# Deeper ring of combine buffers and a longer add lag in the final expert-combine phase

A Trainium2 kernel in raw Bass, reviewed for correctness before it was run.

## The reference

~~~python
import numpy as np
import jax
import jax.numpy as jnp
def _softmax(x, axis=-1):
    return jax.nn.softmax(x, axis=axis)
def _gelu(x):
    return jax.nn.gelu(x, approximate=True)
def _silu(x):
    return jax.nn.silu(x)
def _sigmoid(x):
    return jax.nn.sigmoid(x)
def _layernorm(x, axis=-1, eps=1e-05):
    m = jnp.mean(x, axis=axis, keepdims=True)
    v = jnp.var(x, axis=axis, keepdims=True)
    return (x - m) / jnp.sqrt(v + eps)
def _scatter_add(tgt, idx, src, axis=0):
    return tgt.at[idx].add(src)
def _segment_sum(src, seg, n):
    return jax.ops.segment_sum(src, seg, n)
kernel_name = 'mk_seq_postln_d1_jaxref_r4_fa05a4'
def setup_inputs(seed: int=0):
    np.random.seed(seed)
    _w = jnp.asarray
    def _L0_attn_setup():
        import jax, jax.numpy as jnp
        import numpy as np
        D_MODEL = 256
        NHEAD = 16
        HEAD_DIM = D_MODEL // NHEAD
        def _rope(x, sin, cos):
            half = x.shape[-1] // 2
            x1, x2 = (x[..., :half], x[..., half:])
            rotated = jnp.concatenate([-x2, x1], axis=-1)
            return x * cos + rotated * sin
        key = jax.random.key(seed)
        ks = jax.random.split(key, 9)
        s = 0.02
        x = jax.random.normal(ks[0], (2, 512, D_MODEL), dtype=jnp.float32)
        Wq = jax.random.normal(ks[1], (D_MODEL, D_MODEL), dtype=jnp.float32) * s
        bq = jnp.zeros((D_MODEL,), jnp.float32)
        Wk = jax.random.normal(ks[2], (D_MODEL, D_MODEL), dtype=jnp.float32) * s
        bk = jnp.zeros((D_MODEL,), jnp.float32)
        Wv = jax.random.normal(ks[3], (D_MODEL, D_MODEL), dtype=jnp.float32) * s
        bv = jnp.zeros((D_MODEL,), jnp.float32)
        Wo = jax.random.normal(ks[4], (D_MODEL, D_MODEL), dtype=jnp.float32) * s
        bo = jnp.zeros((D_MODEL,), jnp.float32)
        return {'x': x, 'Wq': Wq, 'bq': bq, 'Wk': Wk, 'bk': bk, 'Wv': Wv, 'bv': bv, 'Wo': Wo, 'bo': bo}
    _L0_attn_in = _L0_attn_setup()
    def _L0_ffn_setup():
        import jax, jax.numpy as jnp
        from jax import lax
        import numpy as np
        D_MODEL = 256
        HIDDEN = 128
        N_EXPERTS = 32
        TOP_K = 2
        B, S = (1, 1024)
        def _moe_group(x2, router_w, wg, wu, wd, top_k):
            T = x2.shape[0]
            n_experts = router_w.shape[1]
            logits = x2 @ router_w
            scores = jax.nn.softmax(logits, axis=-1)
            expert_weights, expert_indices = lax.top_k(scores, top_k)
            flat_e = expert_indices.reshape(-1)
            flat_w = expert_weights.reshape(-1)
            flat_t = jnp.repeat(jnp.arange(T), top_k)
            order = jnp.argsort(flat_e)
            tok = flat_t[order]
            xs = x2[tok]
            group_sizes = jnp.bincount(flat_e, length=n_experts).astype(jnp.int32)
            gate = lax.ragged_dot(xs, wg, group_sizes)
            up = lax.ragged_dot(xs, wu, group_sizes)
            ys = lax.ragged_dot(jax.nn.silu(gate) * up, wd, group_sizes)
            ys = ys * flat_w[order][:, None]
            return jnp.zeros_like(x2).at[tok].add(ys)
        key = jax.random.key(seed)
        ks = jax.random.split(key, 9)
        w = lambda k, shape: jax.random.normal(k, shape, dtype=jnp.float32) * 0.02
        return {'x': jax.random.normal(ks[0], (B, S, D_MODEL), dtype=jnp.float32), 'router_w0': w(ks[1], (D_MODEL, N_EXPERTS)), 'wg0': w(ks[2], (N_EXPERTS, D_MODEL, HIDDEN)), 'wu0': w(ks[3], (N_EXPERTS, D_MODEL, HIDDEN)), 'wd0': w(ks[4], (N_EXPERTS, HIDDEN, D_MODEL)), 'router_w1': w(ks[5], (D_MODEL, N_EXPERTS)), 'wg1': w(ks[6], (N_EXPERTS, D_MODEL, HIDDEN)), 'wu1': w(ks[7], (N_EXPERTS, D_MODEL, HIDDEN)), 'wd1': w(ks[8], (N_EXPERTS, HIDDEN, D_MODEL))}
    _L0_ffn_in = _L0_ffn_setup()
    _d = {'L0_attn_x': _L0_attn_in['x'], 'L0_attn_Wq': _L0_attn_in['Wq'], 'L0_attn_bq': _L0_attn_in['bq'], 'L0_attn_Wk': _L0_attn_in['Wk'], 'L0_attn_bk': _L0_attn_in['bk'], 'L0_attn_Wv': _L0_attn_in['Wv'], 'L0_attn_bv': _L0_attn_in['bv'], 'L0_attn_Wo': _L0_attn_in['Wo'], 'L0_attn_bo': _L0_attn_in['bo'], 'L0_ffn_router_w0': _L0_ffn_in['router_w0'], 'L0_ffn_wg0': _L0_ffn_in['wg0'], 'L0_ffn_wu0': _L0_ffn_in['wu0'], 'L0_ffn_wd0': _L0_ffn_in['wd0'], 'L0_ffn_router_w1': _L0_ffn_in['router_w1'], 'L0_ffn_wg1': _L0_ffn_in['wg1'], 'L0_ffn_wu1': _L0_ffn_in['wu1'], 'L0_ffn_wd1': _L0_ffn_in['wd1']}
    _x0 = _d['L0_attn_x']
    _d['L0_attn_x'] = jax.random.normal(jax.random.fold_in(jax.random.key(seed), 1), (8, 1024, 256), dtype=_x0.dtype)
    del _x0
    return _d
def reference(L0_attn_x, L0_attn_Wq, L0_attn_bq, L0_attn_Wk, L0_attn_bk, L0_attn_Wv, L0_attn_bv, L0_attn_Wo, L0_attn_bo, L0_ffn_router_w0, L0_ffn_wg0, L0_ffn_wu0, L0_ffn_wd0, L0_ffn_router_w1, L0_ffn_wg1, L0_ffn_wu1, L0_ffn_wd1):
    def _L0_attn_ref(x, Wq, bq, Wk, bk, Wv, bv, Wo, bo):
        import jax, jax.numpy as jnp
        import numpy as np
        D_MODEL = 256
        NHEAD = 16
        HEAD_DIM = D_MODEL // NHEAD
        def _rope(x, sin, cos):
            half = x.shape[-1] // 2
            x1, x2 = (x[..., :half], x[..., half:])
            rotated = jnp.concatenate([-x2, x1], axis=-1)
            return x * cos + rotated * sin
        B, L, D = x.shape
        H, Dh = (NHEAD, HEAD_DIM)
        q = (x @ Wq.T + bq).reshape(B, L, H, Dh)
        k = (x @ Wk.T + bk).reshape(B, L, H, Dh)
        v = (x @ Wv.T + bv).reshape(B, L, H, Dh)
        inv_freq = 1.0 / 10000.0 ** (jnp.arange(0, Dh, 2, dtype=jnp.float32) / Dh)
        t = jnp.arange(L, dtype=jnp.float32)
        freqs = jnp.einsum('i,j->ij', t, inv_freq)
        emb = jnp.concatenate([freqs, freqs], axis=-1)
        cos = jnp.cos(emb)[None, :, None, :]
        sin = jnp.sin(emb)[None, :, None, :]
        q = _rope(q, sin, cos)
        k = _rope(k, sin, cos)
        scores = jnp.einsum('bqhd,bkhd->bhqk', q, k) / jnp.sqrt(jnp.float32(Dh))
        attn = jax.nn.softmax(scores, axis=-1)
        out = jnp.einsum('bhqk,bkhd->bqhd', attn, v).reshape(B, L, D)
        return out @ Wo.T + bo
    def _L0_ffn_ref(x, router_w0, wg0, wu0, wd0, router_w1, wg1, wu1, wd1):
        import jax, jax.numpy as jnp
        from jax import lax
        import numpy as np
        D_MODEL = 256
        HIDDEN = 128
        N_EXPERTS = 32
        TOP_K = 2
        B, S = (1, 1024)
        def _moe_group(x2, router_w, wg, wu, wd, top_k):
            T = x2.shape[0]
            n_experts = router_w.shape[1]
            logits = x2 @ router_w
            scores = jax.nn.softmax(logits, axis=-1)
            expert_weights, expert_indices = lax.top_k(scores, top_k)
            flat_e = expert_indices.reshape(-1)
            flat_w = expert_weights.reshape(-1)
            flat_t = jnp.repeat(jnp.arange(T), top_k)
            order = jnp.argsort(flat_e)
            tok = flat_t[order]
            xs = x2[tok]
            group_sizes = jnp.bincount(flat_e, length=n_experts).astype(jnp.int32)
            gate = lax.ragged_dot(xs, wg, group_sizes)
            up = lax.ragged_dot(xs, wu, group_sizes)
            ys = lax.ragged_dot(jax.nn.silu(gate) * up, wd, group_sizes)
            ys = ys * flat_w[order][:, None]
            return jnp.zeros_like(x2).at[tok].add(ys)
        b, s, d = x.shape
        x2 = x.reshape(-1, d)
        out0 = _moe_group(x2, router_w0, wg0, wu0, wd0, TOP_K)
        out1 = _moe_group(x2, router_w1, wg1, wu1, wd1, TOP_K)
        out = (out0 * TOP_K + out1 * TOP_K) / (TOP_K + TOP_K)
        return out.reshape(b, s, d)
    x = L0_attn_x
    x = _layernorm(x + _L0_attn_ref(x, L0_attn_Wq, L0_attn_bq, L0_attn_Wk, L0_attn_bk, L0_attn_Wv, L0_attn_bv, L0_attn_Wo, L0_attn_bo), axis=-1)
    x = _layernorm(x + _L0_ffn_ref(x, L0_ffn_router_w0, L0_ffn_wg0, L0_ffn_wu0, L0_ffn_wd0, L0_ffn_router_w1, L0_ffn_wg1, L0_ffn_wu1, L0_ffn_wd1), axis=-1)
    return x
_drawn_inputs = setup_inputs
def setup_inputs(seed=0):
    import zlib
    import numpy as np
    out = dict(_drawn_inputs(seed))
    spreads = {'L0_attn_bq': (0.0, 0.8),
     'L0_attn_bk': (0.0, 0.8),
     'L0_attn_bv': (0.0, 0.1),
     'L0_attn_bo': (0.0, 0.1)}
    factors = {'L0_attn_Wq': 8.0,
     'L0_attn_Wk': 8.0,
     'L0_attn_Wv': 8.0,
     'L0_ffn_router_w0': 8.0,
     'L0_ffn_wg0': 8.0,
     'L0_ffn_wu0': 8.0,
     'L0_ffn_wd0': 8.0,
     'L0_ffn_router_w1': 8.0,
     'L0_ffn_wg1': 8.0,
     'L0_ffn_wu1': 8.0,
     'L0_ffn_wd1': 8.0}
    for name, (base, spread) in spreads.items():
        noise = np.random.default_rng([zlib.crc32(name.encode()), seed]).standard_normal(out[name].shape)
        drawn = base * np.exp(spread * noise) if base else spread * noise
        out[name] = jnp.asarray(drawn.astype(out[name].dtype))
    for name, factor in factors.items():
        out[name] = (out[name] * factor).astype(out[name].dtype)
    return out
~~~

## The kernel before

This version passed the check below.

Parts that the change does not touch are left out, as marked.

~~~python
import numpy as np
import math
import concourse.bass as bass
from concourse import mybir
from contextlib import ExitStack
F32, BF16, I32, U32 = mybir.dt.float32, mybir.dt.bfloat16, mybir.dt.int32, mybir.dt.uint32
F32R = mybir.dt.float32r
ALU, ACT, AX = mybir.AluOpType, mybir.ActivationFunctionType, mybir.AxisListType
P = 128
L, D, H, DH = 1024, 256, 16, 16
DC = D // P
G = 4
HALF = 512
KC = L // P
UPB = H // G
STEPS = (L // HALF) * KC
SPB = UPB * STEPS
LEAD = STEPS + 6
NPART, NTERM = 2, 3
Q_RUNS, K_RUNS = ((0, 0, 1), (1, 0, 2)), ((0, 0, 2), (2, 0, 1))
ROWS = NTERM * DH
XROWS = ROWS + NPART
SIDE = P // 2
PAIRS_U = G // 2
STACK_DMAS = 2 * (len(Q_RUNS) + len(K_RUNS))
FIRST_STACK_DMAS = 2 * NTERM * G
FIRST_X, FIRST_Y = 16 * 3, 16 * 2
NSTK = 3
NBR, NAR, NPR = 3, 2, 3
VW = DH + 1
PV_LAG = 2
TOP12 = -4096
EPS = 1e-5
NE, HID, NG, TOPK = 32, 128, 2, 2
RSQRT_SEED = 0x5F3759DF
def n_tiles(tokens):
    return (tokens * TOPK + NE * (P - 1)) // P
def n_early(tokens):
    return -(-((tokens - L) * TOPK - NE * (P - 1)) // P)
def n_covered(b):
    return ((b + 1) * L * TOPK + NE * (P - 1)) // P
def const_layout(nb):
    at, out = 0, {}
    for name, width in (("ident", P), ("iota", max(n_tiles(nb * L), nb * NE)), ("scan", KC), ("pid", 1), ("spots", TOPK)):
        out[name] = (at, width)
        at += width
    return out, at
SBUF_FROM, SBUF_TO = 16512, 229344
WCHUNK = 8
def paced(steps):
    due = [next(steps, None)]
    def run(n):
        while due[0] is not None and due[0] <= n:
            due[0] = next(steps, None)
    return run
def schedule(nb):
    b_jobs, a_jobs = {}, {}
    put = lambda jobs, t, *job: jobs.setdefault(t, []).append(job)
    for b in range(nb):
        start, end = SPB * b, SPB * (b + 1)
        for u in range(UPB):
            put(b_jobs, start + STEPS * u - 4, "M", UPB * b + u)
        for c, at in enumerate((start - 56, start - 24)):
            for q in range(QUARTERS):
                put(b_jobs, at + q, "Q", b, c, q)
                put(b_jobs, at + QUARTERS + q, "K", b, c, q)
        for i in range(KC):
            put(b_jobs, start - 7 + i, "V", b, i)
        if b == nb - 1:
            continue
        at = chain_at(nb, b)
        for i in range(KC):
            put(a_jobs, at["O"] + i, "O", b, i)
        for i in range(KC // 2):
            put(b_jobs, at["T"] + i // at["rate"], "T", b, i)
            put(a_jobs, at["L"] + i // at["rate"], "L", b, i)
        put(a_jobs, at["R"], "R", b)
    put(a_jobs, chain_at(nb, nb - 2)["E"], "E")
    return b_jobs, a_jobs
def chain_at(nb, b):
    end = SPB * (b + 1)
    if b < nb - 2:
        at = dict(O=22, norm=23, scale=38, T=48, L=50, x1=48, top2=55, exp=67, route=68, choose=69, marks=72, R=75, ranks=76,
                  rank_sums=77, choices=81)
        rate = 1
    else:
        at = dict(O=22, norm=23, scale=38, T=40, L=41, x1=40, top2=43, exp=45, route=46, choose=46, marks=47, R=48, ranks=49,
                  rank_sums=50, choices=52, table=53, E=55)
        rate = 2
    return dict({name: end + t for name, t in at.items()}, rate=rate)
def list_at(nb, b, t):
    if b < nb - 3:
        return SPB * (b + 2) + (27 if t < KC - 2 else 38) + LISTS * t, 1
    if b == nb - 3:
        return SPB * (b + 2) + 23 + LISTS * t // 2, 2
    return SPB * (b + 1) + 54 + t, 2
BLANK = 4
ROW = D + 1
NSET = 5
SPILL = 3 * P
LISTS = NG * TOPK
QUARTERS = 4
QUARTER = L // QUARTERS
HEADS, LONE_HEADS = (0, 2, 1, 3), (0, 1, 2, 3)
MAX_STEPS, NORM_STEPS, TOP_STEPS, ROUTE_STEPS, RANK_STEPS = 2, 2 * KC + 13, 2 * KC * NG + 2, 8, 11
SPLIT_STEPS = 8
SPILL_STEPS = 5
LAST_RANK_STEPS = 13
NXG, NXT, NY, NBK = 8, 3, 6, 4
NSP = 2 * NY
DEN_AT, NORM_AT, O_AT, SCALE_AT, T_AT, L_AT, TOP_AT, R_AT = 2, 10, 15, 26, 27, 31, 36, 44
OWNER_AT, LIST_AT, MARK_AT, STAGE_AT, W1_AT = (58, 68), (51, 84), 41, 33, 84
FIRST_AT, LAST_AT, ADD_LAG = 9, 7, 4
AHEAD = 8
NGU, HT_LAG, DOWN_LAG = 3, 2, 3
TWO_Y = OWNER_AT[1] + 4
def home(nb):
    return nb * L - 2 * P
def region(nb):
    return P + home(nb)
def list_rows(nb):
    return NE * region(nb) + 2 * SPILL
def scatter_rows(pool, source, g, kk, index, dram):
    return pool.indirect_dma_start(dram["rows"][g], bass.IndirectOffsetOnAxis(ap=index, axis=0), source, None)
def program(nc, nb, dram, cols, width):
    b_jobs, a_jobs = schedule(nb)
    n_steps = SPB * nb
    first = min(b_jobs)
    steps_end = n_steps + PV_LAG
    n_units = UPB * nb
    n_blank = NG * NE // BLANK
    heads_of = lambda t: HEADS if t + LEAD < n_steps else LONE_HEADS
    tokens = nb * L
    TT = nb * KC
    NT = n_tiles(tokens)
    N = NG * NT
    EARLY = n_early(tokens)
    b_no, a_no, nb_all, na_all = {}, {}, 0, 0
    for t in range(first, steps_end):
        if 0 <= t < n_steps:
            for j in heads_of(t):
                b_no[("S", t, j)] = nb_all
                nb_all += 1
        for job in b_jobs.get(t, []):
            b_no[job] = nb_all
            nb_all += 1
        if 0 <= t + LEAD < n_steps:
            a_no[("A", t + LEAD)] = na_all
            na_all += 2
        for job in a_jobs.get(t, []):
            a_no[job] = na_all
            na_all += 1
        if t + LEAD == n_steps - 1:
            b_lone, a_lone = nb_all, na_all
    with ExitStack() as ctx:
        ps = lambda name, shape: ctx.enter_context(nc.psum_tensor(name, shape, F32))
        sem = lambda name: ctx.enter_context(nc.semaphore(name))
        class Region:
            def __init__(self, at, end):
                self.at, self.end = at, end
            def tensor(self, name, shape, dt=F32):
                t = nc.alloc_sbuf_tensor_at(name + "_sb", shape, dt, offset=self.at)
                self.at += -(-math.prod(shape[1:]) * (2 if dt == BF16 else 4) // 32) * 32
                assert self.at <= self.end, (name, self.at, self.end)
                return t
        kept = Region(SBUF_FROM, SBUF_TO)
        sb = kept.tensor
        keep = {
            "rank": sb("rank", [P, TOPK, NG, 2 * KC]),
            "expert": sb("expert", [P, TOPK, NG, 2 * KC]),
            "listed": sb("listed", [P, TOPK, NG, 2 * KC], I32),
            "weight": sb("weight", [P, TOPK, NG, nb * KC]),
            "spill": sb("spill", [P, NG, NE]),
            "counts": sb("counts", [P, nb + 1, NG, NE]),
            "consts": sb("consts", [P, width]),
            "place": sb("place", [P, TOPK, nb * KC], I32),
        }
        early_row = sb("early_row", [2, P], I32)
        WGU, WD, WE = NE * DC * 2 * HID, D, NE // WCHUNK
        w0_at = kept.at
        w1_at = w0_at + 4 * (WGU + (NE + WE) * WD) + 576
        t_at = w1_at + 4 * WGU
        w0 = Region(w0_at, w1_at)
        sb = w0.tensor
        x_t = sb("x_t", [P, DC, L])
        w_q, w_k, w_v = (sb(n, [P, DC, D]) for n in ("w_q", "w_k", "w_v"))
        trig = sb("trig", [P, 2, L])
        feat_qk = sb("feat_qk", [P, 2, L])
        feat = [feat_qk[:, i, :] for i in range(2)]
        swapped_tile = sb("swapped", [P, L])
        parts = [sb(f"parts_{n}", [P, NPART, L]) for n in "qk"]
        q_stack, k_stack = [None] * NSTK, [None] * NSTK
        q_stack[2], k_stack[2] = sb("q_stack2", [P, PAIRS_U, L]), sb("k_stack2", [P, PAIRS_U, L])
        w_o = sb("w_o", [P, DC, D])
        assert w0.at == w0_at + 4 * (WGU + WE * WD)
        q_stack[0], k_stack[0] = sb("q_stack0", [P, PAIRS_U, L]), sb("k_stack0", [P, PAIRS_U, L])
        o_feat, v_sb = [None] * 2, [None] * 2
        o_feat[0] = sb("o_feat0", [P, DC, L])
        v_sb[0] = sb("v_sb0", [P, KC * H * VW + DH])
        w1 = Region(w1_at, t_at)
        sb = w1.tensor
        q_stack[1], k_stack[1] = sb("q_stack1", [P, PAIRS_U, L]), sb("k_stack1", [P, PAIRS_U, L])
        o_feat_at = w1.at
        o_feat[1] = sb("o_feat1", [P, DC, L])
        o_den = sb("o_den", [P, DC, L])
        y = sb("y", [P, KC, D])
        v_sb[1] = sb("v_sb1", [P, KC * H * VW + DH])
        logits = sb("logits", [P, KC * NG, NE])
        shifted = sb("shifted", [P, KC * NG * NE + KC * NG])
        top_val = sb("top_val", [P, KC * NG, 8])
        top_idx = sb("top_idx", [P, KC * NG, 8], U32)
        hot = [sb(f"hot{i}", [P, NG, KC, NE], BF16) for i in range(TOPK)]
        totals_at = w1.at
        totals, incl = (sb(n, [P, NG * NE * KC]) for n in ("totals", "incl"))
        den = sb("den", [P, H * L // P])
        denom = sb("denom", [P, KC * NG])
        stats, mean_var = sb("stats", [P, KC, 6]), sb("mean_var", [P, KC, 2])
        rstd, half_var, newton, shift = (sb(n, [P, KC]) for n in ("rstd", "half_var", "newton", "shift"))
        spilling = sb("spilling", [P, NG])
        tri_bf, ones_bf = (sb(n, [P, P], BF16) for n in ("tri_bf", "ones_bf"))
        router = sb("router", [P, DC, NG * NE])
        scan_bf = sb("scan_bf", [P, NG * NE * KC], BF16)
        maxima = [sb(f"maxima{i}", [P, 2, PAIRS_U * KC]) for i in range(2)]
        max_parts = sb("max_parts", [P, 2, NPART, PAIRS_U * KC])
        max_rows = sb("max_rows", [G * KC * NPART, P])
        attn = Region(t_at, SBUF_TO)
        sb = attn.tensor
        x_rows = [sb(f"x_rows{i}", [P, ROW]) for i in range(2)]
        tiles_at = attn.at
        probs = [sb(f"probs{i}", [P, G, HALF]) for i in range(NPR)]
        o_raw = sb("o_raw", [P, 2, HALF])
        stage = [sb(f"stage{i}", [P, TOPK, ROW]) for i in range(2)]
        bo_row = sb("bo_row", [P, D])
# ... lines 234 to 281 left out
        last_use = lambda b: max(slot for slot, which, t in uses if which and t // KC == b)
        scale_at = lambda b: last_use(b) + ADD_LAG + 5
        out_at = lambda b: scale_at(b) + KC // 2 + 1
        con = lambda name: consts[:, cols[name][0]:cols[name][0] + cols[name][1]]
# ... lines 286 to 906 left out
                yield 6
                vec.wait_ge(s_route, at + 1)
                vec.reciprocal(denom[:, :], denom[:, :]).then_inc(s_route, 1)
                yield 1
            def marks(b):
                half = slice(b % 2 * KC, (b % 2 + 1) * KC)
                vec.wait_ge(s_route, ROUTE_STEPS * b + 6)
                for kk in range(TOPK):
                    vec.tensor_tensor(hot[kk][:, :, :, :],
                                      con("iota")[:, 0:NE].unsqueeze(1).unsqueeze(1).to_broadcast([P, NG, KC, NE]),
                                      keep["expert"][:, kk, :, half].unsqueeze(3).to_broadcast([P, NG, KC, NE]),
                                      ALU.is_equal).then_inc(s_route, 1)
                    yield 6
            def ranks(b):
                at = RANK_STEPS * b
                vec.wait_ge(s_rank, at + 1)
                vec.wait_ge(s_adrain, a_no[("R", b)] + 1)
                vec.tensor_tensor_scan(incl[:, :], scan_bf[:, :], totals[:, :], 0.0, ALU.mult, ALU.add).then_inc(s_rank, 1)
                yield 6
            def early_table():
                vec.wait_ge(s_rank, RANK_STEPS * (nb - 1))
                for _ in owner_table(vec, 0, True):
                    yield 1
            def ranks_of_choices(b):
                at = RANK_STEPS * b
                half = slice(b % 2 * KC, (b % 2 + 1) * KC)
                rr = rank_of[:, :].rearrange("p (g t e) -> p g t e", g=NG, t=KC)
                ii = incl[:, :].rearrange("p (g t e) -> p g t e", g=NG, t=KC)
                vec.wait_ge(s_rank, at + 8)
                vec.tensor_reduce(keep["rank"][:, 0, :, half], ii, AX.X, ALU.add).then_inc(s_rank, 1)
                yield 6
                vec.tensor_reduce(keep["rank"][:, 1, :, half], rr, AX.X, ALU.add).then_inc(s_rank, 1)
                yield 6
                vec.wait_ge(s_rank, at + 10)
                if b >= 2:
                    for i in range(2):
                        vec.wait_ge(s_list[i], 16 * LISTS * KC // 2 * (b - 1))
                vec.scalar_tensor_tensor(listed[:, :, :, half], keep["expert"][:, :, :, half], float(region(nb)),
                                         keep["rank"][:, :, :, half], ALU.mult, ALU.add).then_inc(s_rank, 1)
                yield 1
            chores = [(STEPS * u - 6, 0, split_max(u)) for u in range(n_units)]
            for b in range(nb):
                for c in range(DC):
                    if b or c:
                        chores += [(k_step(b, c) + 8, 0, split_upper(b, c, 0)), (k_step(b, c) + 11, 0, split_upper(b, c, 1))]
                end = SPB * (b + 1)
                if b < nb - 1:
                    at = chain_at(nb, b)
                    chores += [(end + 5, 1, recip(b)), (at["norm"], 2, norm(b)), (at["top2"], 3, top2(b)), (at["route"], 4, route(b)),
                               (at["marks"], 4, marks(b)), (at["ranks"], 5, ranks(b)), (at["choices"], 6, ranks_of_choices(b))]
            chores.append((chain_at(nb, nb - 2)["table"], 7, early_table()))
            def between(t):
                room = 4 if 0 <= t + LEAD < n_steps else 1 << 30
                while True:
                    ready = [x for x in chores if x[0] <= t and (room > 0 or x[1] == 0)]
                    if not ready:
                        break
                    chore = min(ready, key=lambda x: (x[1] != 0, x[0]))
                    cost = next(chore[2], None)
                    if cost is None:
                        chores.remove(chore)
                    else:
                        room -= cost
            vec.wait_ge(s_par, 16 * 7)
            vec.memset(keep["counts"][:, 0, :, :], float(P)).then_inc(s_set, 1)
            for kk in range(TOPK):
                vec.tensor_scalar(keep["place"][:, kk, :], con("iota")[:, 0:nb * KC], float(TOPK * P), con("spots")[:, kk:kk + 1],
                                  ALU.mult, ALU.add).then_inc(s_set, 1)
            vec.tensor_copy(tri_bf[:, :], tri).then_inc(s_set, 1)
            vec.tensor_copy(scan_bf[:, :].rearrange("p (n t) -> p n t", t=KC),
                            con("scan").unsqueeze(1).to_broadcast([P, NG * NE, KC])).then_inc(s_set, 1)
            vec.wait_ge(s_set, NSET)
            for which in range(2):
                rotate(vec, 0, 0, which)
                upper(vec, 0, 0, which)
            for which in range(2):
                lower(vec, 0, 0, which)
            for t in range(first, steps_end):
                ta = t + LEAD
                if 0 <= ta < n_steps:
                    u, i = divmod(ta, STEPS)
                    if i == 0 and u >= 2:
                        vec.wait_ge(s_max, MAX_STEPS * (u - 1))
                    for k in range(2):
                        src = arrived()
                        vec.tensor_reduce(maxima[u % 2][:, 1 - k, i:i + 1], src[:, :, :].rearrange("p a q -> p (a q)"), AX.X,
                                          ALU.max).then_inc(s_adrain, 1)
                between(t)
                for name, *args in a_jobs.get(t, []):
                    if name == "O":
                        add_heads(*args)
                    elif name == "L":
                        take_logits(*args)
                    elif name == "R":
                        take_counts(*args)
                    else:
                        take_early()
            assert not [x for x in chores if next(x[2], None) is not None]
        tiles = Region(tiles_at, SBUF_TO)
        sb = tiles.tensor
        x_rows += [sb(f"x_rows{i}", [P, ROW]) for i in range(2, NXG)]
        x_cols = [sb(f"x_cols{i}", [P, DC, P]) for i in range(NXT)]
        gate = [sb(f"gate{i}", [P, HID]) for i in range(NGU)]
        hidden = [sb(f"hidden{i}", [P, HID]) for i in range(NGU)]
        hidden_t = [sb(f"hidden_t{i}", [P, P]) for i in range(2)]
        y_rows = [sb(f"y_rows{i}", [P, D]) for i in range(NY)]
        back = [sb(f"back{i}", [P, TOPK, ROW]) for i in range(NBK)]
        more = Region(o_feat_at, o_feat_at + 16 * L)
        back += [more.tensor(f"back{i}", [P, TOPK, ROW]) for i in range(NBK, 2 * NBK)]
        spare = sb("spare", [P, 2, NG, P])
        owner_row = [sb(f"owner_row{g}", [4, P], I32) for g in range(NG)]
        spot = [sb(f"spot{i}", [P, 1], I32) for i in range(NSP)]
        stats2, mean_var2 = sb("stats2", [P, 2, KC, 6]), sb("mean_var2", [P, 2, KC, 2])
        rstd2, half_var2, newton2, shift2 = (sb(n, [P, 2, KC]) for n in ("rstd2", "half_var2", "newton2", "shift2"))
        weights0, weights1 = Region(w0_at, w1_at), Region(w1_at, t_at)
        w_gu = [weights0.tensor("w_gu0", [P, WGU]), weights1.tensor("w_gu1", [P, WGU])]
        w_d = weights0.tensor("w_d", [P, (NE + WE) * WD])
        down_at = lambda g: (WE if g == 0 else 0) * WD
        acc = w_gu[0][:, :].rearrange("p (t d) -> p t d", d=D)
        pair_of = lambda x: x.rearrange("p (k d) -> p k d", k=TOPK)
        ring = [b[:, :, 0:D] for b in back[0:NBK]] + [pair_of(w_d[:, (NE * WD + i * TOPK * D):(NE * WD + (i + 1) * TOPK * D)]) for i in range(2)]
        at_end = [pair_of(w_gu[1][:, i * TOPK * D:(i + 1) * TOPK * D]) for i in range(KC)]
        cut_room = Region(w1_at, w1_at + 16 * L)
        ones = cut_room.tensor("ones", [P, P])
        cuts_in = [cut_room.tensor(f"cuts_in{h}", [P, P]) for h in range(2)]
        spare_at = cut_room.tensor("spare_at", [P, 2])
        def table_room(room, S, halves):
            return dict(whole=room("whole", [P, S], I32), bounds=room("bounds", [P, NE + S]), ones=room("table_ones", [P, S]),
                        width=room("width", [P, S]), ends=room("ends", [P, S]), off=room("off", [P, S]),
                        below=room("below", [P, halves, S]), picked=room("picked", [P, halves, S]),
                        **{name: room("table_" + name, [P, halves, NE]) for name in ("mine", "part")},
                        **{name: room("table_" + name, [P, halves]) for name in ("ids", "seg", "base", "first", "held", "moved")})
        early_room = Region(totals_at, totals_at + 16 * HALF)
        early_owner = early_room.tensor("early_owner", [P, 2])
        early_table_room = table_room(lambda name, *x: early_room.tensor("early_" + name, *x), NE, 1)
        table_of_all = table_room(cut_room.tensor, nb * NE, 2)
        owner_of = [cut_room.tensor(f"owner{g}", [P, 2, 2]) for g in range(NG)]
        again_of = [cut_room.tensor(f"again{g}", [P, 2]) for g in range(NG)]
        table_steps = [0]
        def owner_table(vec, g, early):
            S, halves = (NE, 1) if early else ((2 * NE, 2) if g == 0 else (nb * NE, 2))
            k = early_table_room if early else table_of_all
            whole, ones_s, width, ends, off = (k[x][:, 0:S] for x in ("whole", "ones", "width", "ends", "off"))
            bounds = k["bounds"]
            below, picked = (k[x][:, :, 0:S] for x in ("below", "picked"))
            ids, seg, base, first, held, moved = (k[x][:, :] for x in ("ids", "seg", "base", "first", "held", "moved"))
            part = k["part"][:, :, :]
            each = lambda x, n: x.unsqueeze(1).to_broadcast([P, halves, n])
            of_tile = lambda x, n: x.unsqueeze(2).to_broadcast([P, halves, n])
            expert = early_owner[:, 0:1] if early else owner_of[g][:, 0, :]
            row = early_owner[:, 1:2] if early else owner_of[g][:, 1, :]
            def step(ins):
                ins.then_inc(s_table, 1)
                table_steps[0] += 1
                vec.wait_ge(s_table, table_steps[0])
            step(vec.memset(ones_s, 1.0))
            yield
            step(vec.memset(bounds[:, 0:NE], 0.0))
            yield
            if g == 0:
                step(vec.tensor_scalar(whole[:, 0:NE], keep["counts"][:, nb - 1, 0, :], float(P), float(-P), ALU.max, ALU.add))
                if not early:
                    step(vec.tensor_scalar(whole[:, NE:S], keep["counts"][:, nb, 0, :], float(P), -1.0, ALU.max, ALU.add))
            else:
                step(vec.tensor_scalar(whole.rearrange("p (b e) -> p b e", e=NE), keep["counts"][:, 1:nb + 1, 1, :], float(P + 1), -1.0,
                                       ALU.max, ALU.add))
            yield
            step(vec.tensor_scalar(whole, whole, 7, None, ALU.arith_shift_right))
            yield
            step(vec.tensor_copy(bounds[:, NE:NE + S], whole))
            yield
            step(vec.tensor_tensor(width, bounds[:, NE:NE + S], bounds[:, 0:S], ALU.subtract))
            yield
            step(vec.tensor_tensor_scan(ends, ones_s, width, 0.0, ALU.mult, ALU.add))
            yield
            step(vec.tensor_tensor(off, ends, bounds[:, NE:NE + S], ALU.subtract))
            yield
            for h in range(halves):
                step(vec.tensor_scalar(ids[:, h:h + 1], con("pid"), float(h * P), None, ALU.add))
            yield
            step(vec.tensor_tensor(below, each(ends, S), of_tile(ids, S), ALU.is_le))
            yield
            step(vec.tensor_reduce(seg, below, AX.X, ALU.add))
            yield
            step(vec.tensor_scalar(seg, seg, float(S - 1), None, ALU.min))
            yield
            step(vec.tensor_tensor(below, each(con("iota")[:, 0:S], S), of_tile(seg, S), ALU.is_equal))
            yield
            step(vec.tensor_tensor(picked, below, each(off, S), ALU.mult))
            yield
            step(vec.tensor_reduce(base, picked, AX.X, ALU.add))
            yield
            if S == NE:
                mine = below
            else:
                mine = k["mine"][:, :, :]
                step(vec.tensor_reduce(mine, below.rearrange("p h (b e) -> p h e b", e=NE), AX.X, ALU.add))
                yield
            step(vec.tensor_tensor(part, mine, each(con("iota")[:, 0:NE], NE), ALU.mult))
            yield
            step(vec.tensor_reduce(expert, part, AX.X, ALU.add))
            yield
            step(vec.tensor_tensor(first, ids, base, ALU.subtract))
            yield
            step(vec.tensor_scalar(first, first, float(P), float(2 * P), ALU.mult, ALU.add))
            yield
            if not early:
                step(vec.tensor_tensor(part, mine, each(keep["counts"][:, nb, g, :], NE), ALU.mult))
                yield
                step(vec.tensor_reduce(held, part, AX.X, ALU.add))
                yield
                step(vec.tensor_tensor(part, mine, each(keep["spill"][:, g, :], NE), ALU.mult))
                yield
                step(vec.tensor_reduce(moved, part, AX.X, ALU.add))
                yield
                step(vec.tensor_tensor(held, first, held, ALU.min))
                yield
                step(vec.scalar_tensor_tensor(moved, held, float(region(nb)), moved, ALU.is_gt, ALU.mult))
                yield
                step(vec.tensor_tensor(again_of[g][:, :], first, held, ALU.subtract))
                yield
                step(vec.tensor_tensor(first, held, moved, ALU.add))
                yield
            step(vec.scalar_tensor_tensor(row, expert, float(region(nb)), first, ALU.mult, ALU.add))
            yield
            vec.tensor_scalar(row, row, float(-P), None, ALU.add).then_inc(s_owner if early else s_cuts, 1)
            yield
        ps_x = [ps_a[0][:, i, :].rearrange("p (c q) -> p c q", q=P) for i in range(2)]
        ps_g = [ps_a[1][:, 0, :], ps_a[1][:, 1, :], ps_b[2]]
        ps_h, ps_y, ps_id = ps_b[0], [ps_b[1], ps_o], ps_o
        y_bank = lambda m: ps_y[m % 2 if m >= TWO_Y else 0]
        c_no, c_jobs = {}, {}
        for job, slot in ([(("O", i), O_AT + i) for i in range(KC)] + [(("T", i), T_AT + i) for i in range(KC // 2)]
                          + [(("L", i), L_AT + i) for i in range(KC // 2)] + [(("R", i), R_AT + i) for i in range(2)]
                          + [((name, g), OWNER_AT[g] + i) for g in range(NG) for i, name in ((0, "W"), (2, "C"))]):
            assert slot not in c_jobs and slot >= max(c_jobs, default=0)
            c_no[job] = len(c_no)
            c_jobs[slot] = job
        assert OWNER_AT[0] + 2 < EARLY - NXG
        uses = []
        for t in range(TT):
            b, i = divmod(t, KC)
            uses.append((NT + FIRST_AT + 2 * t, 0, t))
            uses.append((NT + n_covered(b) + LAST_AT + (2 if b < nb - 2 else 1) * i, 1, t))
        uses.sort()
        use_no = {(which, t): n for n, (_, which, t) in enumerate(uses)}
        assert all(use_no[0, t] < use_no[1, t] for t in range(TT))
        in_ring = [n for n, (_, which, t) in enumerate(uses) if not (which and t >= TT - KC)]
        place_of = {n: i for i, n in enumerate(in_ring)}
        s_use = [sem(f"ring_in{i}") for i in range(len(ring))]
        s_end = [sem(f"end_in{i}") for i in range(KC)]
        use_full = {}
        full = [0] * len(ring)
        for n in in_ring:
            full[place_of[n] % len(ring)] += 16 * (1 if uses[n][1] else 2)
            use_full[n] = full[place_of[n] % len(ring)]
        s_w0, s_d0 = sem("w_gu0_in"), sem("w_d0_in")
        s_w1, s_d1 = [sem(f"w_gu1_in{c}") for c in range(WCHUNK)], [sem(f"w_d1_in{c}") for c in range(WCHUNK)]
# ... lines 1165 to 1169 left out
        s_placed = [sem(f"y_placed{i}") for i in range(NY)]
        s_again, s_remarked = [sem(f"stage_again{i}") for i in range(2 * NBK)], sem("stage_remarked")
        s_listed = [sem(f"stage_listed{i}") for i in range(2 * NBK)]
        s_cfill, s_cdrain = sem("chain_filled"), sem("chain_drained")
        s_add, s_norm2, s_stat = sem("row_added"), sem("norm2_step"), sem("row_statistics")
        s_scales, s_fin, s_out = sem("scales_ready"), sem("normalised"), sem("out_written")
        SLOTS = out_at(nb - 1) + 1
        HT_FROM = NT + FIRST_AT
        last_order = [*range(NBK, KC), *range(NBK)]
        relist = [(1, nb - 2, t) for t in range(KC)] + [(g, nb - 1, t) for g in range(NG) for t in last_order]
        staged_at = [t if b == nb - 1 else t % NBK for _, b, t in relist]
        use_of_place = [staged_at[:m + 1].count(staged_at[m]) for m in range(len(relist))]
        def attention_over(eng):
# ... lines 1183 to 1190 left out
        def load_down(sp, g, c):
            at = down_at(g) + c * WE * WD
            sp.dma_start(w_d[:, at:at + WE * WD],
                         dram[f"w_d{g}"][:, c * WE:(c + 1) * WE].rearrange("p e d -> p (e d)")).then_inc(s_d1[c] if g else s_d0, 16)
        def placed(eng, n):
            eng.wait_ge(s_placed[n % NY], 16 * (n // NY + 1))
# ... lines 1197 to 1235 left out
        def finish_sync(sp):
            def load_stage(m):
                g, b, t = relist[m]
                n, i = b * KC + t, staged_at[m]
                if use_of_place[m] > 1:
                    sp.wait_ge(s_listed[i], 16 * TOPK * (use_of_place[m] - 1))
                sp.dma_start(back[i][:, :, 0:D], dram["x1"][n * P:(n + 1) * P, :].unsqueeze(1).to_broadcast([P, TOPK, D])
                             ).then_inc(s_again[i], 16)
            def chain():
# ... lines 1245 to 1268 left out
            def weights():
                for i, c in enumerate((0, 1, 4, 5, 6, 7, 2, 3)):
# ... lines 1271 to 1274 left out
                    if c == 2:
                        all_listed(sp, 3 * KC - NBK)
                    load_gate_up(sp, 1, c)
                for c in range(1, WCHUNK):
# ... lines 1279 to 1282 left out
            def combined():
                for n, (slot, which, t) in enumerate(uses):
# ... lines 1285 to 1295 left out
                    if n in place_of:
                        r = place_of[n] % len(ring)
                        if place_of[n] >= len(ring):
                            sp.wait_ge(s_add, TOPK * (in_ring[place_of[n] - len(ring)] + 1))
                        if which == 0:
                            sp.dma_start(acc[:, t, :], dram["x1"][t * P:(t + 1) * P, :]).then_inc(s_use[r], 16)
                        sp.dma_start(ring[r], rows).then_inc(s_use[r], 16)
                    else:
                        if t % KC == 0:
# ... lines 1305 to 1319 left out
        def finish_gpsimd(pool):
# ... lines 1321 to 1325 left out
            def mark(m):
                g, b, t = relist[m]
                n, i = b * KC + t, staged_at[m]
                pool.wait_ge(s_again[i], 16 * use_of_place[m])
                pool.tensor_copy(back[i][:, :, D:ROW].bitcast(I32), keep["place"][:, :, n:n + 1]).then_inc(s_remarked, 1)
            def scatter(m, kk):
                g, b, t = relist[m]
                half, i = b % 2 * KC + t, staged_at[m]
                scatter_rows(pool, back[i][:, kk, :], g, kk, listed[:, kk, g, half:half + 1], dram).then_inc(s_listed[i], 16)
            def listing():
                for m in range(KC):
# ... lines 1337 to 1430 left out
        def finish_tensor(pe):
# ... lines 1432 to 1460 left out
            def down(n, e):
# ... lines 1462 to 1469 left out
                elif n > 0:
                    pe.wait_ge(s_yr, n if n <= TWO_Y else n - 1)
                pe.matmul(y_bank(n)[:, 0:D], hidden_t[n % 2][:, :], w_d[:, bass.ds(e * D + down_at(g), D)],
                          start=True, stop=True).then_inc(s_down, 1)
            def project_out(i):
# ... lines 1475 to 1539 left out
        def finish_vector(vec):
# ... lines 1541 to 1737 left out
            def combined():
                for n, (slot, which, t) in enumerate(uses):
                    yield slot + ADD_LAG
                    if n in place_of:
                        r = place_of[n] % len(ring)
                        rows = ring[r]
                        vec.wait_ge(s_use[r], use_full[n])
                    else:
# ... lines 1746 to 1839 left out
def host_arrays(inp, nb):
# ... lines 1841 to 1858 left out
    for g in range(NG):
        out[f"w_gu{g}"] = np.ascontiguousarray(np.stack([by_chunk(inp[f"ffn_wg{g}"]), by_chunk(inp[f"ffn_wu{g}"])], axis=3))
        out[f"w_d{g}"] = np.ascontiguousarray(inp[f"ffn_wd{g}"].transpose(1, 0, 2))
    return out
def build(nc, nb, a):
# ... lines 1864 to 1866 left out
    dram["parts"] = nc.dram_tensor("parts_dram", [nb * DC, 2, NPART, P, L], F32, kind="Internal").ap()
    dram["den"] = nc.dram_tensor("den_dram", [nb, H, L], F32, kind="Internal").ap()
    dram["inv"] = nc.dram_tensor("inv_dram", [nb, H, L], F32, kind="Internal").ap()
    dram["x1"] = nc.dram_tensor("x1_dram", [tokens, D], F32, kind="Internal").ap()
    dram["rows"] = [nc.dram_tensor(f"rows_dram{g}", [list_rows(nb), ROW], F32, kind="Internal").ap() for g in range(NG)]
    dram["y"] = [nc.dram_tensor(f"y_dram{g}", [tokens * TOPK + n_tiles(tokens) * P, D], F32, kind="Internal").ap() for g in range(NG)]
    program(nc, nb, dram, cols, width)
def kernel(**inputs):
# ... lines 1875 to 1879 left out
    args = {name: nc.dram_tensor(name, v.shape, mybir.dt.from_np(v.dtype), kind="ExternalInput").ap()
            for name, v in arrays.items()}
    args["out"] = nc.dram_tensor("out", (nb, L, D), F32, kind="ExternalOutput").ap()
# ... lines 1883 to 1885 left out
~~~

## The change

The combine phase loads pairs of expert output rows into a ring of SBUF buffers, and the vector engine adds them into `acc` a few slots later. The change lets the ring use all eight `back` tiles plus the two pieces at the end of `w_d`, ten entries instead of six. It also raises `ADD_LAG` from 4 to 6, so that each row load has more slots in which to land before its add. The loads should then hide better behind the second group's expert tiles.

~~~diff
--- before.py
+++ after.py
@@ -109,9 +109,9 @@
 NXG, NXT, NY, NBK = 8, 3, 6, 4
 NSP = 2 * NY
 DEN_AT, NORM_AT, O_AT, SCALE_AT, T_AT, L_AT, TOP_AT, R_AT = 2, 10, 15, 26, 27, 31, 36, 44
 OWNER_AT, LIST_AT, MARK_AT, STAGE_AT, W1_AT = (58, 68), (51, 84), 41, 33, 84
-FIRST_AT, LAST_AT, ADD_LAG = 9, 7, 4
+FIRST_AT, LAST_AT, ADD_LAG = 9, 7, 6
 AHEAD = 8
 NGU, HT_LAG, DOWN_LAG = 3, 2, 3
 TWO_Y = OWNER_AT[1] + 4
 def home(nb):
@@ -1023,9 +1023,9 @@
         w_d = weights0.tensor("w_d", [P, (NE + WE) * WD])
         down_at = lambda g: (WE if g == 0 else 0) * WD
         acc = w_gu[0][:, :].rearrange("p (t d) -> p t d", d=D)
         pair_of = lambda x: x.rearrange("p (k d) -> p k d", k=TOPK)
-        ring = [b[:, :, 0:D] for b in back[0:NBK]] + [pair_of(w_d[:, (NE * WD + i * TOPK * D):(NE * WD + (i + 1) * TOPK * D)]) for i in range(2)]
+        ring = [b[:, :, 0:D] for b in back] + [pair_of(w_d[:, (NE * WD + i * TOPK * D):(NE * WD + (i + 1) * TOPK * D)]) for i in range(2)]
         at_end = [pair_of(w_gu[1][:, i * TOPK * D:(i + 1) * TOPK * D]) for i in range(KC)]
         cut_room = Region(w1_at, w1_at + 16 * L)
         ones = cut_room.tensor("ones", [P, P])
         cuts_in = [cut_room.tensor(f"cuts_in{h}", [P, P]) for h in range(2)]
~~~

## The check

The check is the build for the chip, then a run in the instruction-level simulator with its race detector on. The run must end, and the outputs must be finite and agree with the reference within bounds. The ways it can end:

A. it passes
B. a data race: two accesses to the same memory (SBUF, PSUM or DRAM) that nothing orders, a PSUM bank conflict among them
C. a semaphore race: a wait that different increments can meet, or an increment or clear that is not ordered with a wait and can change what the wait sees
D. deadlock or hang: instructions wait on each other for ever, whether the build finds the cycle, the simulator stops, or the run times out
E. NaN or inf turns up in an output or on the way
F. wrong values: finite, but they differ from the reference by more than the check allows
G. a read of memory that was never written or still holds another tile's data, or an access out of bounds
H. the build refuses the kernel: no space, an operand or instruction that the hardware rules do not allow, or a check of the builder such as low-precision accumulation
I. the chip stops the program with an error

## The review, before the run

**Ring bookkeeping.** `s_use` is sized by `len(ring)`, and `use_full` and `place_of[n] % len(ring)` are derived from the same list. SP and the vector engine therefore agree on ten entries. Reuse is guarded by `sp.wait_ge(s_add, TOPK * (in_ring[place_of[n] - len(ring)] + 1))`. Safe.

**Lag against depth.** The busiest stretch is about 1.5 uses per slot: group 0 every second slot, plus `b >= nb-2` once per slot. Six slots of lag need about nine entries, and ten exist. Before, four slots needed six. `scale_at` and `out_at` follow `ADD_LAG`. No new wait cycle is visible.

**Shapes.** `b[:, :, 0:D]` is valid for every `back` tile. `back` already has eight entries when `ring` is built. Four more semaphores are needed; the total is not visible, so a small build risk remains.

**Where back[4..7] live.** They come from `more = Region(o_feat_at, o_feat_at + 16 * L)`.
- `q_stack1` and `k_stack1` take 8192 bytes each, so `o_feat_at = w1_at + 16384`.
- Each `back` tile is 2056 bytes padded to 2080, so the four occupy offsets 16384 to 24704 from `w1_at`.
- `w_gu[1]` starts at `w1_at` and holds 16384 floats, which is 65536 bytes, or 2048 bytes per expert.
- With the expert-major layout that the chunked load suggests, these four tiles lie on the gate/up weights of group 1's experts 8 to 12.

The old code respected this overlap. `weights()` loads chunks in the order `(0, 1, 4, 5, 6, 7, 2, 3)` and calls `all_listed(sp, 3 * KC - NBK)` before chunk 2. So `back[4..7]` are staging buffers only until group 1's weights arrive, and the old ring stopped at `back[0:NBK]`. `at_end` also lies in `w_gu[1]`, but only the last batch's loads use it.

**When the ring writes there.** With nb = 8, NT = 159. Ring uses start at `NT + FIRST_AT + 2 * t`, inside group 1's tiles. Uses 4 to 7 go to `back[4..7]` at slots NT+17, 19, 21 and 23. They have no `s_add` wait, because `place_of` is below ten. Later passes come at NT+37 to 43, NT+55 to 58, and then about every ten slots.

**Who still reads there.** Group 1's owner table is built over `counts[:, 1:nb + 1, 1, :]` with segments ordered (batch, expert). Every batch walks through all the experts again. Experts 8 to 12 thus recur until near slot 2·NT, and PE reads their weights from `w_gu[1]`.

**What orders the two.** In the visible code PE never waits for `s_use`. SP's ring guard is `s_add`, which counts vector adds and says nothing about the gate/up matmuls of tiles later than the add.
- Early batch-0 reads may be ordered before the first overwrite, through SP's row-loading waits.
- Some later reads may fall after the overwrite, through the vector engine's add and later evacuations. Those would read activation rows in place of weights.
- Between a ring DMA's issue and its add there are six slots in which PE has no path from that DMA. With four overlapping entries per ten-slot cycle, an overlapping load is in flight most of the time. About two or three tiles per batch use experts 8 to 12, so some read lands in an open window.

The detector should report a DMA write to `back[4..7]` against a matmul read of `w_gu[1]` before outputs are compared. If register-offset reads escaped it, the destroyed weights would give finite wrong values for tokens routed to experts 8 to 12 of group 1.

**Other ring entries.** The two `w_d` pieces start at `NE * WD`. Group 1 uses `down_at(1) = 0`, so it ends exactly there. Safe. `back[0..3]` lie in the tiles region, away from the weights.

**Least trusted place:** `ring = [b[:, :, 0:D] for b in back] + ...`.

A 3%, B 74%, C 1%, D 2%, E 1%, F 15%, G 1%, H 3%, I 0%.

Forecast: B

## The result

The version read memory that it had not written, or went out of bounds.

~~~text
RuntimeError: Attempt to read data for sbuf tensor w_gu1_sb_169 (id: 126) accessed memory that's potentially conflicting with
  - back4_sb_143 (line 162, 
~~~

## The repair

A later version passed the same check. Against the failing version:

~~~diff
--- before.py
+++ after.py
@@ -1012,25 +1012,26 @@
         y_rows = [sb(f"y_rows{i}", [P, D]) for i in range(NY)]
         back = [sb(f"back{i}", [P, TOPK, ROW]) for i in range(NBK)]
         more = Region(o_feat_at, o_feat_at + 16 * L)
         back += [more.tensor(f"back{i}", [P, TOPK, ROW]) for i in range(NBK, 2 * NBK)]
         spare = sb("spare", [P, 2, NG, P])
         owner_row = [sb(f"owner_row{g}", [4, P], I32) for g in range(NG)]
         spot = [sb(f"spot{i}", [P, 1], I32) for i in range(NSP)]
         stats2, mean_var2 = sb("stats2", [P, 2, KC, 6]), sb("mean_var2", [P, 2, KC, 2])
         rstd2, half_var2, newton2, shift2 = (sb(n, [P, 2, KC]) for n in ("rstd2", "half_var2", "newton2", "shift2"))
+        ring_rows = sb("ring_rows", [P, TOPK, D])
         weights0, weights1 = Region(w0_at, w1_at), Region(w1_at, t_at)
         w_gu = [weights0.tensor("w_gu0", [P, WGU]), weights1.tensor("w_gu1", [P, WGU])]
         w_d = weights0.tensor("w_d", [P, (NE + WE) * WD])
         down_at = lambda g: (WE if g == 0 else 0) * WD
         acc = w_gu[0][:, :].rearrange("p (t d) -> p t d", d=D)
         pair_of = lambda x: x.rearrange("p (k d) -> p k d", k=TOPK)
-        ring = [b[:, :, 0:D] for b in back] + [pair_of(w_d[:, (NE * WD + i * TOPK * D):(NE * WD + (i + 1) * TOPK * D)]) for i in range(2)]
+        ring = [b[:, :, 0:D] for b in back[0:NBK]] + [ring_rows[:, :, :]] + [pair_of(w_d[:, (NE * WD + i * TOPK * D):(NE * WD + (i + 1) * TOPK * D)]) for i in range(2)]
         at_end = [pair_of(w_gu[1][:, i * TOPK * D:(i + 1) * TOPK * D]) for i in range(KC)]
         cut_room = Region(w1_at, w1_at + 16 * L)
         ones = cut_room.tensor("ones", [P, P])
         cuts_in = [cut_room.tensor(f"cuts_in{h}", [P, P]) for h in range(2)]
         spare_at = cut_room.tensor("spare_at", [P, 2])
         def table_room(room, S, halves):
             return dict(whole=room("whole", [P, S], I32), bounds=room("bounds", [P, NE + S]), ones=room("table_ones", [P, S]),
                         width=room("width", [P, S]), ends=room("ends", [P, S]), off=room("off", [P, S]),
                         below=room("below", [P, halves, S]), picked=room("picked", [P, halves, S]),
~~~

## Which parts matter

Each of these was run through the same check:

- only the part of the repair at lines 1021 to 1021 (from `weights0, weights1 = Region(w0_at, w1_at), Region(w1_at, t_at)`) of the failing version: read memory that it had not written, or went out of bounds, as before

## Why

**The fault.** One line causes it: `ring = [b[:, :, 0:D] for b in back] + ...`. It lets ring loads write `back[4]` to `back[7]`, which share bytes with the weights `w_gu[1]`.

**The addresses.**
- `q_stack1` and `k_stack1` are `[P, PAIRS_U, L]` in fp32, 8192 bytes each per partition, so `o_feat_at` is `w1_at` + 16384.
- `more = Region(o_feat_at, o_feat_at + 16 * L)` puts `back4` there. Each tile holds 2·257 floats, 2056 bytes padded to 2080, so the four tiles span offsets 16384 to 24704.
- `w_gu[1]` starts at `w1_at` and is `WGU` = 32·512 floats, 65536 bytes, or 2048 per expert. If experts lie one after another (the load is left out), `back4` starts exactly on expert 8.
- `at_end` covers 8·2048 = 16384 bytes and stops where `back4` begins. It is not the overlapping view.

**The order of events.** In the printed lines, the earlier code used these four tiles only for staging. `weights()` loads its chunks in the order `(0, 1, 4, 5, 6, 7, 2, 3)` and calls `all_listed(sp, 3 * KC - NBK)` before chunk 2. The weights therefore arrive over those bytes after the listing that the call waits for, and nothing is meant to write there again while group 1 runs.

After the change, ring place 4 is `back4`. With nb = 8, NT is 159 and use 4 has slot NT + 9 + 2·4 = NT + 17, inside group 1's tiles. `sp.dma_start(ring[r], rows)` then puts activation rows over the weights, and no printed line reloads them. A later read through `w_gu1_sb` meets bytes that now belong to `back4_sb`. As far as it is printed, the message names that pair.

**The repair.** The cure is in the `ring` line, which goes back to `back[0:NBK]`. No ring load can then reach `w_gu[1]`. This removes the overwrite itself and does not merely silence the check.

The added `ring_rows = sb("ring_rows", [P, TOPK, D])` takes its space from `tiles`, which lies above `t_at`, where the weights end. The run of that part alone failed as before, so allocating the tile cures nothing while the ring still holds `back[4]` to `back[7]`. The line is needed only because the repaired ring names it.

The diff leaves `ADD_LAG` at 6 and that version passes, so the longer lag is not the fault. For nb = 8 the `uses` slots never coincide: group-0 uses fall at odd offsets from NT, group-1 uses at even offsets through batch 5, and the last two batches come after group 0 has ended. At one use per slot, and if a load is issued at its slot (that line is left out), seven entries let the add of use n−7 come one slot before load n, while six would put it on the same slot. The smaller edit, `back[0:NBK]` and the two `w_d` pieces with `ADD_LAG` 6, is not run.

**Not settled.** The message is cut off. It does not show which instruction read, for which expert, or whether that read was ordered after the ring write. The gate/up matmul and the weight load are left out.

## On a chip

It would do harm on a chip: by the printed addresses the ring DMA really replaces weights of group 1 with activation rows, and a later gate/up matmul would use them. The likely result is finite wrong values for tokens sent to the overwritten experts, with no error raised. This rests on the code's address arithmetic and on the unprinted weight layout being expert-major; no chip run is shown.

## The review in hindsight

The review named the cause, down to the ring line, the 16384-byte offset and the experts hit, but chose B and gave G 1%.

The step that went wrong is "The detector should report a DMA write to `back[4..7]` against a matmul read of `w_gu[1]` before outputs are compared." It assumed that missing order would be the first thing reported. `w_gu1` and `back4` are separate named tensors over the same bytes, and the simulator refuses a read through one while the bytes belong to the other, even where the two are ordered.

The review had the needed event in hand: "Those would read activation rows in place of weights." Such a read is of another tile's data, yet it was counted only towards wrong values. No printed line reloads chunk 2 or 3 after the first ring pass, so every later read of those experts would meet the refusal, while a race needs a read in an open window.

A side error: "about 1.5 uses per slot" is too high. Group-0 uses end at slot NT + 135 and batch 6's group-1 uses begin at NT + 150, so for nb = 8 the rate never exceeds one per slot. The "about nine entries" that followed was wrong too; the repair passes with seven.

## What to carry to other kernels

When a change adds existing buffers to a ring or pool, work out each buffer's byte range and list every other tensor placed over it. A buffer that was safe in an earlier phase may lie on data that is live in the later one; a special load order or a partial slice such as `back[0:NBK]` can be a sign of that. Where two named tensors share bytes, a read through one after a write through the other can be refused for that alone, so settle who owns the bytes before looking for missing order. Allocating fresh space cures nothing until the uses move to it.
